# Double-buffered one-hot chunks and relocated tables in the routing part of an attention + MoE kernel, with earlier setup work on the scalar and vector engines

A Trainium2 kernel in raw Bass, reviewed for correctness before it was run.

## The reference

~~~python
import numpy as np
import jax
import jax.numpy as jnp
def _softmax(x, axis=-1):
    return jax.nn.softmax(x, axis=axis)
def _gelu(x):
    return jax.nn.gelu(x, approximate=True)
def _silu(x):
    return jax.nn.silu(x)
def _sigmoid(x):
    return jax.nn.sigmoid(x)
def _layernorm(x, axis=-1, eps=1e-05):
    m = jnp.mean(x, axis=axis, keepdims=True)
    v = jnp.var(x, axis=axis, keepdims=True)
    return (x - m) / jnp.sqrt(v + eps)
def _scatter_add(tgt, idx, src, axis=0):
    return tgt.at[idx].add(src)
def _segment_sum(src, seg, n):
    return jax.ops.segment_sum(src, seg, n)
kernel_name = 'mk_xattn_ffn_d1_seqx_r4_8d4906'
def setup_inputs(seed: int=0):
    np.random.seed(seed)
    _w = jnp.asarray
    def _rec_inputs():
        import jax
        import jax.numpy as jnp
        _rk = jax.random.key(seed)
        x = 0.0002417 + 0.9998 * jax.random.normal(jax.random.fold_in(_rk, 1), (4, 1024, 256), jnp.float32)
        _lenS = 1024 - jax.random.randint(jax.random.fold_in(_rk, 7), (4,), 0, max(1, 1024 // 4) + 1, jnp.int32)
        _lenS2 = 154 - jax.random.randint(jax.random.fold_in(_rk, 8), (4,), 0, max(1, 154 // 4) + 1, jnp.int32)
        _ctx_1024P = jax.random.normal(jax.random.fold_in(_rk, 11), (4, 16, 256), jnp.float32)
        _ctx_1024c = jax.random.dirichlet(jax.random.fold_in(_rk, 511), 0.3 * jnp.ones((16,), jnp.float32), (4, 154))
        _ctx_1024t = jnp.einsum('bsk,bkd->bsd', _ctx_1024c, _ctx_1024P)
        _ctx_1024t = _ctx_1024t * jax.lax.rsqrt(jnp.mean(jnp.square(_ctx_1024t)) + 1e-12) * 0.953939
        ctx_1024 = 7.22013e-05 + 1.00017 * (_ctx_1024t + 0.3 * jax.random.normal(jax.random.fold_in(_rk, 611), (4, 154, 256), jnp.float32))
        return (x, ctx_1024)
    x, ctx_1024 = _rec_inputs()
    def _L0_xattn_setup():
        import jax, jax.numpy as jnp
        import numpy as np
        D_MODEL = 256
        B, S = (4, 512)
        key = jax.random.key(seed)
        ks = jax.random.split(key, 10)
        s = 1.0 / np.sqrt(D_MODEL)
        return {'k': jax.random.normal(ks[0], (B, S, D_MODEL), jnp.float32), 'v': jax.random.normal(ks[1], (B, S, D_MODEL), jnp.float32), 'q': jax.random.normal(ks[2], (B, S, D_MODEL), jnp.float32), 'Wk': jax.random.normal(ks[3], (D_MODEL, D_MODEL), jnp.float32) * s, 'Wv': jax.random.normal(ks[4], (D_MODEL, D_MODEL), jnp.float32) * s, 'bv': jnp.zeros((D_MODEL,), jnp.float32), 'Wq': jax.random.normal(ks[5], (D_MODEL, D_MODEL), jnp.float32) * s, 'bq': jnp.zeros((D_MODEL,), jnp.float32), 'Wo': jax.random.normal(ks[6], (D_MODEL, D_MODEL), jnp.float32) * s, 'bo': jnp.zeros((D_MODEL,), jnp.float32)}
    _L0_xattn_all = _L0_xattn_setup()
    _L0_xattn_in = {k: v for k, v in _L0_xattn_all.items() if k in ('Wk', 'Wv', 'bv', 'Wq', 'bq', 'Wo', 'bo')}
    del _L0_xattn_all
    def _L0_ffn_setup():
        import jax, jax.numpy as jnp
        import numpy as np
        D_MODEL = 256
        N_EXPERTS = 8
        TOP_K = 2
        HIDDEN = 4 * D_MODEL
        key = jax.random.key(seed)
        ks = jax.random.split(key, 6)
        B, S = (2, 512)
        x = jax.random.normal(ks[0], (B, S, D_MODEL), dtype=jnp.float32)
        shared_w1 = jax.random.normal(ks[1], (HIDDEN, D_MODEL), dtype=jnp.float32) * 0.02
        shared_w2 = jax.random.normal(ks[2], (D_MODEL, HIDDEN), dtype=jnp.float32) * 0.02
        experts_w1 = jax.random.normal(ks[3], (N_EXPERTS, HIDDEN, D_MODEL), dtype=jnp.float32) * 0.02
        experts_w2 = jax.random.normal(ks[4], (N_EXPERTS, D_MODEL, HIDDEN), dtype=jnp.float32) * 0.02
        gate_w = jax.random.normal(ks[5], (N_EXPERTS, D_MODEL), dtype=jnp.float32) * 0.02
        return {'x': x, 'shared_w1': shared_w1, 'shared_w2': shared_w2, 'experts_w1': experts_w1, 'experts_w2': experts_w2, 'gate_w': gate_w}
    _L0_ffn_all = _L0_ffn_setup()
    _L0_ffn_in = {k: v for k, v in _L0_ffn_all.items() if k in ('shared_w1', 'shared_w2', 'experts_w1', 'experts_w2', 'gate_w')}
    del _L0_ffn_all
    return {'x': x, 'ctx_1024': ctx_1024, 'L0_xattn_Wk': _L0_xattn_in['Wk'], 'L0_xattn_Wv': _L0_xattn_in['Wv'], 'L0_xattn_bv': _L0_xattn_in['bv'], 'L0_xattn_Wq': _L0_xattn_in['Wq'], 'L0_xattn_bq': _L0_xattn_in['bq'], 'L0_xattn_Wo': _L0_xattn_in['Wo'], 'L0_xattn_bo': _L0_xattn_in['bo'], 'L0_ffn_shared_w1': _L0_ffn_in['shared_w1'], 'L0_ffn_shared_w2': _L0_ffn_in['shared_w2'], 'L0_ffn_experts_w1': _L0_ffn_in['experts_w1'], 'L0_ffn_experts_w2': _L0_ffn_in['experts_w2'], 'L0_ffn_gate_w': _L0_ffn_in['gate_w']}
def reference(x, ctx_1024, L0_xattn_Wk, L0_xattn_Wv, L0_xattn_bv, L0_xattn_Wq, L0_xattn_bq, L0_xattn_Wo, L0_xattn_bo, L0_ffn_shared_w1, L0_ffn_shared_w2, L0_ffn_experts_w1, L0_ffn_experts_w2, L0_ffn_gate_w):
    import jax
    import jax.numpy as jnp
    def _L0_xattn_ref(k, v, q, Wk, Wv, bv, Wq, bq, Wo, bo):
        import jax, jax.numpy as jnp
        import numpy as np
        D_MODEL = 256
        B, S = (4, 512)
        kp = jnp.einsum('bsd,ed->bse', k, Wk)
        vp = jnp.einsum('bsd,ed->bse', v, Wv) + bv
        qp = jnp.einsum('bsd,ed->bse', q, Wq) + bq
        scale = 1.0 / jnp.sqrt(jnp.float32(kp.shape[-1]))
        scores = jnp.einsum('bqd,bkd->bqk', qp, kp) * scale
        probs = jax.nn.softmax(scores, axis=-1)
        ctx = jnp.einsum('bqk,bkd->bqd', probs, vp)
        return jnp.einsum('bqd,ed->bqe', ctx, Wo) + bo
    def _L0_ffn_ref(x, shared_w1, shared_w2, experts_w1, experts_w2, gate_w):
        import jax, jax.numpy as jnp
        import numpy as np
        D_MODEL = 256
        N_EXPERTS = 8
        TOP_K = 2
        HIDDEN = 4 * D_MODEL
        B, S, D = x.shape
        T = B * S
        x_flat = x.reshape(T, D)
        shared = jnp.einsum('td,dh->th', x_flat, shared_w1.T)
        shared = jnp.einsum('th,hd->td', jax.nn.silu(shared), shared_w2.T)
        gate_logits = x_flat @ gate_w.T
        top_k_gates, top_k_idx = jax.lax.top_k(gate_logits, TOP_K)
        top_k_gates = jax.nn.softmax(top_k_gates, axis=1)
        gates = jnp.zeros((T, N_EXPERTS), dtype=x.dtype)
        gates = gates.at[jnp.arange(T)[:, None], top_k_idx].set(top_k_gates)
        h = jnp.einsum('td,ehd->teh', x_flat, experts_w1)
        expert_out = jnp.einsum('teh,edh->ted', jax.nn.silu(h), experts_w2)
        selected = jnp.einsum('ted,te->td', expert_out, gates)
        return (shared + selected).reshape(B, S, D)
    x = x + _L0_xattn_ref(ctx_1024, ctx_1024, _layernorm(x, axis=-1), L0_xattn_Wk, L0_xattn_Wv, L0_xattn_bv, L0_xattn_Wq, L0_xattn_bq, L0_xattn_Wo, L0_xattn_bo)
    x = x + _L0_ffn_ref(_layernorm(x, axis=-1), L0_ffn_shared_w1, L0_ffn_shared_w2, L0_ffn_experts_w1, L0_ffn_experts_w2, L0_ffn_gate_w)
    return x
_drawn_inputs = setup_inputs
def setup_inputs(seed=0):
    import zlib
    import numpy as np
    out = dict(_drawn_inputs(seed))
    spreads = {'L0_xattn_bv': (0.0, 0.1), 'L0_xattn_bq': (0.0, 0.354), 'L0_xattn_bo': (0.0, 0.1)}
    factors = {}
    for name, (base, spread) in spreads.items():
        noise = np.random.default_rng([zlib.crc32(name.encode()), seed]).standard_normal(out[name].shape)
        drawn = base * np.exp(spread * noise) if base else spread * noise
        out[name] = jnp.asarray(drawn.astype(out[name].dtype))
    for name, factor in factors.items():
        out[name] = (out[name] * factor).astype(out[name].dtype)
    return out
~~~

## The kernel before

This version passed the check below.

Parts that the change does not touch are left out, as marked.

~~~python
from contextlib import ExitStack
import concourse.bass as bass
from concourse import mybir
F32 = mybir.dt.float32
F16 = mybir.dt.float16
BF16 = mybir.dt.bfloat16
I32 = mybir.dt.int32
U32 = mybir.dt.uint32
ALU = mybir.AluOpType
ACT = mybir.ActivationFunctionType
AX = mybir.AxisListType
SUM = bass.bass_isa.ReduceOp.add
P = 128
def xattn_moe_kernel(nc, x, ctx_in, Wk, Wv, bv, Wq, bq, Wo, bo, sw1, sw2, ew1, ew2, gate_w, out):
    B, S, D = x.shape
    C = ctx_in.shape[1]
    E, HID, _ = ew1.shape
    KD = D // P
    KH = HID // P
    C2 = C - P
    NT = B * S // P
    JT = S // P
    R = 2 * P
    SHARED = B * S // R
    ROUTED = (2 * B * S + E * (R - 1)) // R
    SH1 = 9
    SH2 = SHARED - SH1
    NF = SHARED + ROUTED
    HALVES = 2 * ROUTED
    BANKS = HID * R // P // 512
    CB = KH // BANKS
    NS = E + 1
    SLOT = 4 * KD * HID
    EPS = 1e-5
    ROW_SCALE_LOG = 11
    ROW_SCALE = float(1 << ROW_SCALE_LOG)
    NEG_SCALE = -float(D) ** -0.5
    LAST = NT - JT
    GROUP = 4
    MOMENT_STEPS = 17
    LN_LAG = 12
    AHEAD = 4
    CONSTANTS = 7
    assert KD == 2 and CB * R == 512 and D * 2 == 512 and NT % 4 == 0
    sb_list = ExitStack()
    with sb_list as es:
        def sb(name, shape, dt):
            return es.enter_context(nc.sbuf_tensor(name, shape, dt))
        def sem(name):
            return es.enter_context(nc.semaphore(name))
        rows_dram = nc.dram_tensor("ln_rows", [NT * P, 2 * D], F16, kind="Internal").ap()
        y_dram = nc.dram_tensor("expert_rows", [ROUTED * R, D], F32, kind="Internal").ap()
# ... lines 53 to 87 left out
        NSL = NS - 1
# ... lines 89 to 107 left out
        bv_c = su[:, o + 898:o + 900]
        u_c = su[:, o + 900:o + 902]
        bo_r = su[0:1, o + 902:o + 1158]
        graw = su[0:E, o + 1158:o + 1158 + D]
        assert o + 1158 + D <= 3 * SLOT // 2
        xn = work[:, 0:512].rearrange("p (u d) -> p u d", u=2)
        xnT = work[:, 512:1024].rearrange("p (u k t) -> p u k t", u=2, k=2)
        sc = work[:, 1024:1024 + 2 * C].rearrange("p (u c) -> p u c", u=2)
        pT = work[:, 1408:1920].rearrange("p (u k t) -> p u k t", u=2, k=2)
        rout = sb("rout", [P, 2048], F32)
        raws = [stage[:, :], rout[:, :]]
        squares = work[:, 4608:5120].bitcast(BF16)
        def ln_buffers(t):
            return (t[:, 0:512].rearrange("p (u d) -> p u d", u=2),
                    t[:, 512:1024].rearrange("p (u k t) -> p u k t", u=2, k=2),
                    t[:, 1024:2048].bitcast(F16).rearrange("p (u d) -> p u d", u=4))
        ln_beside = ln_buffers(work[:, 1920:3968])
        ln_last = ln_buffers(stage[:, :])
        hring = work[:, 0:2048].bitcast(F16).rearrange("p (g s n) -> p g s n", g=BANKS, s=2)
        sring = work[:, 2048:3072].rearrange("p (g n) -> p g n", g=2)
        xT = [work[:, a:a + 512].bitcast(F16).rearrange("p (s k t) -> p s k t", s=2, k=2)
              for a in (4608, 3072)]
        xg = work[:, 4096:4608].bitcast(F16).rearrange("p (h d) -> p h d", h=2)
        ybuf = work[:, 3584:4096]
        def table(i):
            return rout[:, 256 * i:256 * (i + 1)]
        lg, tmp, oh1, oh2, lg2, incl, slotf, rmask = (table(i) for i in range(8))
        def by_token(t):
            return t.rearrange("p (i e) -> p i e", e=E)
        def by_expert(t):
            return t.rearrange("p (e i) -> p e i", e=E)
        nt32 = sb("nt32", [P, 10, NT], F32)
        m1, m2, sel1, sel2, ex, den = (nt32[:, i, :] for i in range(6))
        halff = nt32[:, 6:8, :]
        posf = nt32[:, 8:10, :]
        esm = sb("esm", [P, 6, E], F32)
        cnt_i = sb("cnt_i", [P, E], I32)
        efirst = sb("efirst", [P, E], F32)
        RC = 8
        CHUNKS = 2 * NT // RC
        oh_pos = stage[:, 0:RC * P // 2].bitcast(BF16).rearrange("p (q n) -> p q n", q=RC)
        hw = RC * HALVES // 2
        oh_row = [rout[:, hw * q:hw * (q + 1)].bitcast(BF16).rearrange("p (q n) -> p q n", q=RC)
                  for q in range(2)]
        assert 2 * hw <= 1280 and NT % RC == 0
        tkf = rout[:, 1280:1280 + 2 * HALVES]
        eoh = rout[:, 0:ROUTED * E].rearrange("p (j e) -> p j e", e=E)
        eot = rout[:, 512:512 + ROUTED * E].rearrange("p (j e) -> p j e", e=E)
        ejf = rout[:, 1024:1024 + ROUTED]
        iot = sb("iot", [P, ROUTED], F32)
        ioe = sb("ioe", [P, E], F32)
        grow = stage[:, 0:2048].rearrange("p (u k d) -> p u k d", u=4, k=2)
        ps = [es.enter_context(nc.psum_tensor(f"bank{i}", [P, 512], F32)) for i in range(8)]
        pXT, pSC, pPT, pPV = ps[0:4]
        pW = [ps[4 + q] for q in (0, 1, 2, 0, 1, 2, 0, 1)]
        W_BACK = (2, 2, 5, 3, 3, 3, 3, 3)
        pZT, pLG = ps[7][:, 0:D], ps[7][:, D:D + NT * E]
        pH = [ps[i] for i in range(BANKS)]
        pY, pT16 = ps[4], ps[5][:, :].bitcast(F16).rearrange("p (s k t) -> p s k t", s=2, k=2)
        pPre, pTot, pTok = ps[6], ps[7], ps[6]
        names = """x0 x1 x2 x3 w_in c_in b_in const_ready ones_ready u_ready bv_bc u_bc su_pe su_ev values_ready dchain
            pchain raw_in0 raw_in1 raw_sq all_sq scale_step moment_step scale_ready wt_ps whi wlo xn_done xt_ps
            xnt_done sc_ps sc_sum sc_done exp_done pt_ps ptt_done pv_ps rinv_done x2_done stat_done
            z_done z_hi z_lo zt_ps ztt_done lg_ps rows0 rows1 rows2 rows3 gate_diff gate_exp mask_ready count_ps
            oneh_ready tok_ps routed_ready slots_ready tabs0 rows_in xg_t xt_done h_ps silu_done hi_done lo_done
            y_ps y_done y_store idx_ready grow_in0 grow_in1 grow_in2 grow_in3 comb_part
            comb_done out_st passed""".split()
        sm = {n: sem(n) for n in names}
        raw_in = [sm["raw_in0"], sm["raw_in1"]]
        rows_st = [sm[f"rows{i}"] for i in range(4)]
        grow_in = [sm[f"grow_in{i}"] for i in range(4)]
        block = es.enter_context(nc.Block())
        def alone(eng):
            eng.sem_inc(sm["passed"], 1)
        def combined(m):
            ends = [0] + [min(-(-NT * q // (SH2 - 1)), 2 * (SH1 + q)) for q in range(1, SH2)] + [NT]
            return range(ends[m - 1], ends[m])
        FULL = -(-LN_LAG // JT)
        def of_first(b):
            return isinstance(b, int) and b == 0
        LAST_BANKS = ((4, 5), (6, 7))
        CHOOSE, COUNT, PLACES, ONE_HOT = 10, 12, 13, 15
        TABLES = ONE_HOT + 2 * CHUNKS + 2
        assert TABLES + 3 <= BANKS * SH1
        def last_norm(tau, g):
            z = LAST + BANKS * tau + g - 1
            return z if LAST <= z <= NT else None
        def w1_part(slot_off, s, k, lo, n):
            at = slot_off + (s * KD + k) * HID + lo
            return wflat[:, bass.ds(at, n)]
        def w2_part(slot_off, s, c):
            at = slot_off + 2 * KD * HID + (s * KH + c) * D
            return wflat[:, bass.ds(at, D)]
        def tile_pairs(eng, lo, hi, body):
            if lo % 2 and lo < hi:
                body(lo, 1)
                lo += 1
# ... lines 205 to 214 left out
        def _(sp):
# ... lines 216 to 225 left out
            for b in range(B):
                sp.dma_start(xres[:, b * JT:(b + 1) * JT, :],
                             x[b].rearrange("(p j) d -> p j d", j=JT)).then_inc(sm[f"x{b}"], 16)
            def load_w1(t, src):
                if not isinstance(t, int) or t > 0:
                    sp.wait_ge(sm["wt_ps"], 8 * t - 4)
                sp.dma_start(raws[0].rearrange("p (c d) -> p c d", c=KH), src).then_inc(raw_in[0], 16)
            def load_w2(t, src):
                if not isinstance(t, int) or t > 0:
                    sp.wait_ge(sm["wt_ps"], 8 * t)
                sp.dma_start(raws[1].rearrange("p (a h) -> p a h", a=KD), src).then_inc(raw_in[1], 16)
            load_w1(0, sw1.rearrange("(c p) d -> p c d", p=P))
            load_w2(0, sw2.rearrange("(a p) h -> p a h", p=P))
# ... lines 239 to 263 left out
            def store_y(j, u):
                sp.wait_ge(sm["y_done"], j + SH1 + 1)
                sp.dma_start(y_dram[bass.ds(j * R, R), :].rearrange("(h p) d -> p h d", p=P),
                             ybuf.rearrange("p (h d) -> p h d", h=2)).then_inc(sm["y_store"], 16)
            tile_pairs(sp, 0, ROUTED, store_y)
            for i in range(0, NT, 2):
                sp.wait_ge(sm["comb_done"], i + 2)
                if i // 2 >= SH1:
                    sp.wait_ge(sm["y_done"], ROUTED + i // 2 + 1)
                b, j = i // JT, i % JT
                sp.dma_start(out[b].rearrange("(p j) d -> p j d", j=JT)[:, j:j + 2, :],
# ... lines 275 to 277 left out
        def _(pool):
# ... lines 279 to 302 left out
            def across(t, m):
                pool.wait_ge(sm["raw_sq"], 4 * t + 2 * m + 2)
                if not isinstance(t, int) or t > 0:
                    pool.wait_ge(sm["scale_ready"], 2 * t + m - 1)
                alone(pool)
                pool.partition_all_reduce(asq[:, m, :], psq[:, m, :], P, SUM)\
                    .then_inc(sm["all_sq"], 1)
            def low(z, w):
                pool.wait_ge(sm["z_hi"], z + 1)
# ... lines 312 to 342 left out
            def rows_by_slot(j, u):
                pool.wait_ge(sm["xg_t"], j + SH1)
                alone(pool)
                pool.tensor_copy(idx[:, :], tok[:, bass.ds(2 * j, 2)]).then_inc(sm["idx_ready"], 1)
# ... lines 347 to 368 left out
            back_tile(1)
            pool.wait_ge(sm["y_store"], 16 * ROUTED)
            for m in range(1, SH2):
                if m + 1 < SH2:
# ... lines 373 to 378 left out
        def _(pe):
            pe.wait_ge(sm["const_ready"], 1)
            pe.wait_ge(sm["c_in"], 16 * 2 * B)
            n = [0]
            def bank_read(step):
                batch, part = divmod(step - 9, 3)
                if step < 9:
                    pe.wait_ge(sm["su_ev"], step + 1)
                elif part < 2:
                    pe.wait_ge(sm["su_ev"], 9 + 2 * batch + part + 1)
# ... lines 389 to 435 left out
            for c in range(2):
                pe.matmul(q[:, 0:D], bvbc[:, c, :], woT[:, c, :], start=(c == 0), stop=False)
            pe.matmul(q[:, 0:D], ones_f[0:1, :], bo_r, start=False, stop=True).then_inc(sm["su_pe"], 1)
            for b in range(B):
                q = bank()
# ... lines 441 to 446 left out
                q = bank()
                pe.wait_ge(sm["u_bc"], 1)
                for a in range(KD):
                    last = pe.matmul(q[:, 0:C], ubc[:, a, :], ctxT[:, b, a, :], start=(a == 0), stop=(a == 1))
# ... lines 451 to 491 left out
            def weight_bank(t, g):
                q = pW[g]
                m = g // 4
                if g % 4 == 0:
                    pe.wait_ge(raw_in[m], 16 * t + 16)
                if g >= 3 or not isinstance(t, int) or t > 0:
                    pe.wait_ge(sm["wlo"], 8 * t + g + 1 - W_BACK[g])
# ... lines 499 to 507 left out
            TRANSFERS = ((None, 0, 1), (2, 3, None), (4, 5, None), (6, 7, None))
            def step(i, t, s, b1, b3, beside=lambda place: None):
                start, middle, end = TRANSFERS[s]
                transpose_x(i, s % 2)
# ... lines 512 to 578 left out
            def up(tau, u, g, off):
# ... lines 580 to 582 left out
                if not isinstance(tau, int) or tau > 0:
                    pe.wait_ge(sm["silu_done"], n - BANKS + 1)
                for r in range(CB):
                    c = g * CB + r
# ... lines 587 to 593 left out
            def down(tau, g, off):
                pe.wait_ge(sm["lo_done"], BANKS * tau + g + 1)
                if g == 0 and (not isinstance(tau, int) or tau > 0):
                    pe.wait_ge(sm["y_done"], tau)
# ... lines 598 to 635 left out
            def fixed(tau):
                return 0
            def count():
                mask = slotf[:, 0:128].bitcast(BF16)
                pe.wait_ge(sm["mask_ready"], 1)
                pe.matmul(pPre[:, 0:NT * E], upper[:, :], mask, start=True, stop=True)
                pe.matmul(pTot[:, 0:NT * E], ones_b[:, :], mask, start=True, stop=True)\
                    .then_inc(sm["count_ps"], 1)
            def invert(c):
                pe.wait_ge(sm["oneh_ready"], c + 1)
                for q in range(RC):
                    for h in range(2):
                        last = pe.matmul(pTok[:, h * HALVES:(h + 1) * HALVES], oh_pos[:, q, :],
                                         oh_row[h][:, q, :], start=(c == 0 and q == 0 and h == 0),
                                         stop=(c == CHUNKS - 1 and q == RC - 1), skip_group_check=True)
                last.then_inc(sm["tok_ps"], 1)
            pe.wait_ge(sm["const_ready"], CONSTANTS)
            pe.wait_ge(sm["wlo"], 8 * (NS - 1) + 2)
            transpose_rows(0, 0)
            def beside_first(tau, g):
                if tau == 0 and g < 2:
                    pe.wait_ge(sm["xt_done"], 1)
                    for q in LAST_BANKS[g]:
                        weight_bank(NS - 1, q)
                step = BANKS * tau + g
                if step == COUNT:
                    count()
                c, half = divmod(step - ONE_HOT - 2, 2)
                if half == 0 and 0 <= c < CHUNKS:
                    invert(c)
                z = last_norm(tau, g)
                if z is not None:
                    if z > LAST:
                        logits(z - 1, (z - 1) % 4, ln_last)
                    if z < NT:
                        transpose_z(z, z % 4, ln_last)
            ffn(0, 0, fixed, None, beside=lambda g: beside_first(0, g))
            for tau in range(1, SH1):
                ffn(tau, tau % 2, fixed, fixed, more=tau < SH1 - 1, beside=lambda g: beside_first(tau, g))
            pe.wait_ge(sm["routed_ready"], 1)
            ffn(SH1, SH1 % 2, offset, fixed, late=True)
            tile_pairs(pe, SH1 + 1, SH1 + ROUTED, lambda tau, u: ffn(tau, u, offset, offset))
            tau = SH1 + ROUTED
            ffn(tau, tau % 2, fixed, offset)
            tile_pairs(pe, tau + 1, NF - 1, lambda tau, u: ffn(tau, u, fixed, fixed))
            ffn(NF - 1, (NF - 1) % 2, fixed, fixed, more=False)
            down(NF - 1, 2, 0)
            down(NF - 1, 3, 0)
        @block.scalar
        def _(act):
            def take(step):
                act.wait_ge(sm["su_pe"], step + 1)
                return ps[step % 4]
            for b in range(B):
                q = take(b)
                act.activation(ctxT[:, b, :, :], q[:, :].rearrange("p (k n) -> p k n", k=2)[:, :, 0:C],
                               ACT.Copy).then_inc(sm["su_ev"], 1)
            q = take(4)
            act.activation(woT.rearrange("p c d -> p (c d)"), q[:, :], ACT.Copy).then_inc(sm["su_ev"], 1)
            q = take(5)
            act.activation(fa.rearrange("p c d -> p (c d)"), q[:, :], ACT.Copy).then_inc(sm["su_ev"], 1)
            q = take(6)
            act.activation(u_c, q[:, 0:2], ACT.Copy).then_inc(sm["u_ready"], 1)
            act.activation(gateT[:, :, :].rearrange("p k e -> p (k e)"), q[:, 16:16 + 2 * E], ACT.Copy)\
                .then_inc(sm["su_ev"], 1)
            q = take(7)
            act.activation(fc.rearrange("p c d -> p (c d)"), q[:, :], ACT.Copy).then_inc(sm["su_ev"], 1)
            q = take(8)
            act.activation(cbs, q[:, 0:D], ACT.Copy).then_inc(sm["su_ev"], 1)
            for b in range(B):
                q = take(9 + 3 * b)
                act.activation(ktn[:, b, :, :], q[:, :].rearrange("p (k n) -> p k n", k=2)[:, :, 0:C],
                               ACT.Copy, scale=NEG_SCALE).then_inc(sm["su_ev"], 1)
                q = take(10 + 3 * b)
                act.activation(biasn[:, b, :], q[:, 0:C], ACT.Copy, scale=NEG_SCALE).then_inc(sm["su_ev"], 1)
            def x_to_sbuf(i, u):
                act.wait_ge(sm["xt_ps"], i + 1)
                if not isinstance(i, int) or i >= 2:
                    act.wait_ge(sm["sc_ps"], i - 1)
                act.activation(xnT[:, u, :, :].rearrange("p k t -> p (k t)"), pXT[:, 0:D], ACT.Copy)\
                    .then_inc(sm["xnt_done"], 1)
            def exponentials(i, u, r):
                act.wait_ge(sm["sc_done"], i + 1)
                act.activation(sc[:, u, :], sc[:, u, :], ACT.Exp, bias=negmax[:, u:u + 1], scale=-1.0,
                               accum_out=rowsum[:, r:r + 1]).then_inc(sm["exp_done"], 1)
            def p_to_sbuf(i, u):
                act.wait_ge(sm["pt_ps"], i + 1)
                if not isinstance(i, int) or i >= 2:
                    act.wait_ge(sm["pv_ps"], i - 1)
                act.activation(pT[:, u, 0, :], pPT[:, 0:P], ACT.Copy).then_inc(sm["ptt_done"], 1)
                act.activation(pT[0:C2, u, 1, :], pPT[0:C2, P:2 * P], ACT.Copy).then_inc(sm["ptt_done"], 1)
            def weight_high(t, g):
                m, q = g // 4, pW[g]
                if g % 4 == 0:
                    act.wait_ge(sm["scale_ready"], 2 * t + m + 1)
                act.wait_ge(sm["wt_ps"], 8 * t + g + 1)
                alone(act)
                at = t * SLOT + (m * 2 * KD * HID) + (g % 4) * 512
                act.activation(wflat[:, bass.ds(at, 512)], q[:, :], ACT.Copy,
                               scale=wscale[:, m, bass.ds(t, 1)]).then_inc(sm["whi"], 1)
            def raw_squares(t, m, h):
                n = 4 * t + 2 * m + h
                act.wait_ge(raw_in[m], 16 * t + 16)
                if not isinstance(t, int) or t > 0:
                    act.wait_ge(sm["all_sq"], 2 * t + m - 1)
                if not isinstance(t, int) or n > 0:
                    act.wait_ge(sm["raw_sq"], n)
                act.activation(squares, raws[m][:, h * 1024:(h + 1) * 1024], ACT.Square,
                               accum_out=psq[:, m, h:h + 1]).then_inc(sm["raw_sq"], 1)
            def high(z, w, bufs):
                act.wait_ge(sm["z_done"], z + 1)
                act.wait_ge(rows_st[w % 4], 4 * (AHEAD + z - w % 4))
                act.activation(bufs[2][:, w % 4, 0:D], bufs[0][:, w % 2, :], ACT.Copy).then_inc(sm["z_hi"], 1)
            def z_to_sbuf(z, w, bufs):
                act.wait_ge(sm["zt_ps"], AHEAD + z + 1)
                act.wait_ge(sm["lg_ps"], AHEAD + z - 1)
                act.activation(bufs[1][:, w % 2, :, :].rearrange("p k t -> p (k t)"), pZT, ACT.Copy)\
                    .then_inc(sm["ztt_done"], 1)
            def att(i, b, j):
                one = not isinstance(i, int)
                s = j % 4
                t, tp = b * (JT // 4) + j // 4, b * (JT // 4) + (j - 1) // 4
                z = i - LN_LAG
                if one or i < NT:
# ... lines 760 to 762 left out
                if one or 0 <= i - 1 < NT:
                    exponentials(i - 1, (s - 1) % 2, (s - 1) % 4)
                if (one or i < NT or s < 2) and s % 2 == 1:
                    raw_squares(t + s // 2, 1 - s // 2, 1)
                if one or z >= 0:
                    high(z, s, ln_beside)
                if one or 0 <= i - 2 < NT:
                    p_to_sbuf(i - 2, s % 2)
                if one or i < NT:
                    weight_high(t, 2 * s)
                if one or z >= 0:
                    z_to_sbuf(z, s, ln_beside)
                if (one or i < NT or s < 2) and s % 2 == 0:
                    raw_squares(t + s // 2, 1 - s // 2, 0)
            act.sem_inc(sm["ztt_done"], AHEAD)
            for h in range(2):
                raw_squares(0, 0, h)
            for i in range(FULL * JT):
                att(i, i // JT, i % JT)
            with act.Fori(FULL, B) as b:
                for j in range(JT):
                    att(b * JT + j, b, j)
            for j in range(4):
                att(NT + j, B, j)
                if j == 2:
                    act.wait_ge(sm["sc_ps"], NT)
                for g in ((), (), (0, 1, 2), (3,))[j]:
                    weight_high(NS - 1, g)
            act.wait_ge(sm["x2_done"], NT)
            def hidden(tau, u, beside=lambda g: None):
                for g in range(BANKS):
                    n = BANKS * tau + g
                    act.wait_ge(sm["h_ps"], n + 1)
                    if not isinstance(tau, int) or n >= 2:
# ... lines 797 to 801 left out
                    if not isinstance(tau, int) or tau > 0:
                        act.wait_ge(sm["y_ps"], n - BANKS + 1)
                    alone(act)
                    act.activation(hring[:, g, 0, :], sring[:, g % 2, :], ACT.Copy,
                                   scale=tab[:, 1, bass.ds(tau, 1)]).then_inc(sm["hi_done"], 1)
                    beside(g)
            def beside_first(tau, g):
                if tau == 0 and g < 2:
                    for q in LAST_BANKS[g]:
                        weight_high(NS - 1, q)
                z = last_norm(tau, g)
                if z is not None and z < NT:
                    high(z, z % 4, ln_last)
                    z_to_sbuf(z, z % 4, ln_last)
# ... lines 816 to 827 left out
        def _(dve):
# ... lines 829 to 833 left out
            def moment_step(q, at, n, target, linked):
# ... lines 835 to 860 left out
                else:
                    linked(dve.scalar_tensor_tensor(out=b if q < MOMENT_STEPS - 1 else y, in0=a, scalar=1.5,
                                                    in1=b, op0=ALU.add, op1=ALU.mult))
            def row(i):
                return xres[:, bass.ds(i, 1), :].rearrange("p a d -> p (a d)")
            dve.memset(ones_f, 1.0).then_inc(sm["ones_ready"], 1)
            dve.wait_ge(sm["ones_ready"], 1)
            dve.wait_ge(sm["b_in"], 64)
            link(dve.tensor_scalar(bvbc[:, 0, :], ones_f, bv_c[:, 0:1], None, ALU.mult))
            dve.tensor_scalar(bvbc[:, 1, :], ones_f, bv_c[:, 1:2], None, ALU.mult).then_inc(sm["bv_bc"], 1)
            for i in range(NT):
                if i % JT == 0:
                    dve.wait_ge(sm[f"x{i // JT}"], 16)
                last = dve.bn_stats(stats[:, i, :], xres[:, i, :])
            link(last)
            dve.wait_ge(sm["u_ready"], 1)
            link(dve.tensor_scalar(ubc[:, 0, :], ones_f, u_c[:, 0:1], None, ALU.mult))
            dve.tensor_scalar(ubc[:, 1, :], ones_f, u_c[:, 1:2], None, ALU.mult).then_inc(sm["u_bc"], 1)
            for q in range(MOMENT_STEPS):
                moment_step(q, 0, NT, 1.0, link)
            for b in range(B):
                dve.wait_ge(sm["su_pe"], 9 + 3 * b + 3)
                q = ps[(11 + 3 * b) % 4]
                dve.wait_ge(sm["su_ev"], 9)
                link(dve.tensor_tensor(vct[:, b, 0, :], q[:, 0:D], cbs, ALU.add))
                dve.tensor_tensor(vct[0:C2, b, 1, :], q[0:C2, D:2 * D], cbs[0:C2, :], ALU.add)\
                    .then_inc(sm["values_ready"], 1)
            def scale(t, m):
                dve.wait_ge(sm["all_sq"], 2 * t + m + 1)
                q = 3 * (2 * t + m)
                dve.tensor_tensor(norm2[:, 0:1], asq[:, m, 0:1], asq[:, m, 1:2], ALU.add)\
# ... lines 892 to 956 left out
            def att(i, b, j):
# ... lines 958 to 966 left out
                if one or i >= LN_LAG:
                    dve.wait_ge(sm["moment_step"], MOMENT_STEPS * (b * (JT // GROUP) + j // GROUP - 2))
                    second_norm(i - LN_LAG, s, ln_beside)
                if s % 2 == 0:
# ... lines 971 to 1018 left out
            dve.wait_ge(sm["z_lo"], AHEAD + LAST)
            dve.wait_ge(sm["raw_sq"], 4 * NS)
            rows_to_sbuf(0, 0)
            dve.wait_ge(sm["moment_step"], MOMENT_STEPS * (NT // GROUP - 1))
            dve.wait_ge(sm["const_ready"], CONSTANTS)
            def hidden_low(tau, g):
                dve.wait_ge(sm["hi_done"], BANKS * tau + g + 1)
                dve.scalar_tensor_tensor(out=hring[:, g, 1, :], in0=sring[:, g % 2, :],
                                         scalar=tab[:, 1, bass.ds(tau, 1)], in1=hring[:, g, 0, :],
                                         op0=ALU.mult, op1=ALU.subtract).then_inc(sm["lo_done"], 1)
            def add_shared(i, tau):
                dve.wait_ge(sm["y_ps"], BANKS * tau + BANKS)
                two = xres[:, bass.ds(2 * i, 2), :].rearrange("p a d -> p (a d)")
                dve.scalar_tensor_tensor(out=two, in0=pY[:, :], scalar=inv2[:, 0:1], in1=two,
# ... lines 1033 to 1037 left out
            def expert_rows(tau):
                dve.wait_ge(sm["y_ps"], BANKS * tau + BANKS)
                if not isinstance(tau, int) or tau > SH1:
                    dve.wait_ge(sm["y_store"], 16 * (tau - SH1))
                dve.tensor_scalar(ybuf, pY[:, :], tab[:, 2, bass.ds(tau, 1)], None, ALU.mult)\
                    .then_inc(sm["y_done"], 1)
# ... lines 1044 to 1056 left out
            def beside_first(tau, g):
                step = BANKS * tau + g
                if step < 2:
                    for q in LAST_BANKS[g]:
                        weight_low(NS - 1, q)
                if step == 0:
                    second_norm(LAST, 0, ln_last)
                if step in (1, 2, 3):
                    for q in range(6 * (step - 1), min(6 * step, MOMENT_STEPS)):
                        group_moment(NT // GROUP - 1, q)
                if step == 3:
                    dve.wait_ge(sm["moment_step"], MOMENT_STEPS * (NT // GROUP))
                if step in (CHOOSE, CHOOSE + 1):
                    choose(step - CHOOSE)
                if step in (PLACES, PLACES + 1):
                    places(step - PLACES)
                c, half = divmod(step - ONE_HOT, 2)
                if 0 <= c < CHUNKS:
                    one_hot(c, half)
                if step == TABLES - 1:
                    slot_rows()
                if TABLES <= step < TABLES + 3:
                    (tile_weights, tile_scales, gate_weights)[step - TABLES]()
                z = last_norm(tau, g)
                if z is not None and z < NT:
                    if z + 1 < NT:
                        second_norm(z + 1, (z + 1) % 4, ln_last)
                    low(z, z % 4, ln_last)
            def over_experts(t):
                return t.rearrange("p (i a) -> p i a", a=1).to_broadcast([P, NT, E])
            def choose(k):
                first = efirst[:, :].rearrange("p (a e) -> p a e", a=1).to_broadcast([P, NT, E])
                if k == 0:
                    dve.wait_ge(sm["lg_ps"], AHEAD + NT)
                    link(dve.tensor_copy(lg, pLG))
# ... lines 1092 to 1095 left out
                link(dve.tensor_reduce(sel, by_token(tmp), AX.X, ALU.max))
                link(dve.tensor_tensor(by_token(oh), by_token(tmp), over_experts(sel), ALU.is_equal))
                if k == 0:
                    link(dve.scalar_tensor_tensor(out=lg2, in0=oh, scalar=-3.0e38, in1=lg,
# ... lines 1100 to 1107 left out
            def places(part):
# ... lines 1109 to 1124 left out
                link(dve.tensor_tensor(slotf, slotf, pPre[:, 0:NT * E], ALU.add))
                link(dve.tensor_tensor(by_expert(slotf), by_expert(slotf),
                                       base.rearrange("p (e a) -> p e a", a=1).to_broadcast([P, E, NT]),
                                       ALU.add))
            def split_places():
                for k, oh in enumerate((oh1, oh2)):
                    link(dve.tensor_tensor(by_token(tmp), by_token(oh),
                                           slotf.rearrange("p (e i) -> p i e", e=E), ALU.mult))
                    link(dve.tensor_reduce(posf[:, k, :], by_token(tmp), AX.X, ALU.add))
                pair = lg2[:, 0:2 * NT].bitcast(U32).rearrange("p (k i) -> p k i", k=2)
                link(dve.tensor_copy(slot_u[:, :, :], posf))
                link(dve.tensor_scalar(pair, slot_u[:, :, :], 7, None, ALU.logical_shift_right))
                link(dve.tensor_copy(halff, pair))
                link(dve.tensor_scalar(pair, slot_u[:, :, :], P - 1, None, ALU.bitwise_and))
                link(dve.tensor_copy(posf, pair))
            def one_hot(c, half):
                k, i0 = c * RC // NT, c * RC % NT
                def spread(t, w):
                    return t.rearrange("p (q a) -> p q a", a=1).to_broadcast([P, RC, w])
                if half == 0:
                    if c:
                        dve.wait_ge(sm["tok_ps"], c)
                    link(dve.tensor_tensor(oh_pos, iota_b[:, :].rearrange("p (a n) -> p a n", a=1)
                                           .to_broadcast([P, RC, P]), spread(posf[:, k, i0:i0 + RC], P),
                                           ALU.is_equal))
                    link(dve.tensor_tensor(oh_row[0], iota_b[:, 0:HALVES].rearrange("p (a n) -> p a n", a=1)
                                           .to_broadcast([P, RC, HALVES]),
                                           spread(halff[:, k, i0:i0 + RC], HALVES), ALU.is_equal))
                else:
                    link(dve.tensor_scalar(oh_row[1], oh_row[0], iota_p[:, 0:1], None, ALU.mult))
                    dve.tensor_tensor(oh_row[0], oh_row[0], spread(iot[:, i0:i0 + RC], HALVES), ALU.mult)\
                        .then_inc(sm["oneh_ready"], 1)
            def slot_rows():
                dve.wait_ge(sm["tok_ps"], CHUNKS)
                link(dve.tensor_copy(tkf, pTok[:, 0:2 * HALVES]))
                dve.scalar_tensor_tensor(out=tok[:, :], in0=tkf[:, 0:HALVES], scalar=float(P),
                                         in1=tkf[:, HALVES:2 * HALVES], op0=ALU.mult, op1=ALU.add)\
                    .then_inc(sm["slots_ready"], 1)
            def routed_tiles(t):
                return t.rearrange("p (j a) -> p j a", a=1).to_broadcast([P, ROUTED, E])
            def experts(t):
                return t.rearrange("p (a e) -> p a e", a=1).to_broadcast([P, ROUTED, E])
            def tile_weights():
                cinc = esm[:, 2, :]
                link(dve.tensor_tensor(eoh, routed_tiles(iot[:, :]), experts(cinc), ALU.is_ge))
                link(dve.tensor_reduce(ejf, eoh, AX.X, ALU.add))
                link(dve.tensor_scalar(ejf, ejf, float(E - 1), None, ALU.min))
                link(dve.tensor_scalar(woff[:, SH1:SH1 + ROUTED], ejf, 1.0, float(SLOT), ALU.add, ALU.mult))
                link(dve.tensor_tensor(eoh, experts(ioe[:, :]), routed_tiles(ejf), ALU.is_equal))
            def tile_scales():
                for q, src in enumerate((inv1, hsc, inv2)):
                    link(dve.tensor_tensor(eot, eoh, experts(src[:, 1:NS]), ALU.mult))
                    link(dve.tensor_reduce(tab[:, q, SH1:SH1 + ROUTED], eot, AX.X, ALU.add))
                dve.sem_inc(sm["routed_ready"], 1)
            def gate_weights():
                dve.wait_ge(sm["gate_exp"], 1)
                link(dve.tensor_scalar(den, ex, 1.0, None, ALU.add))
                link(dve.reciprocal(gates[:, 0, :], den))
                link(dve.tensor_tensor(gates[:, 1, :], ex, gates[:, 0, :], ALU.mult))
            for tau in range(SH1):
                ffn(tau, tau % 2, front if tau else None, more=tau < SH1 - 1,
                    beside=lambda g: beside_first(tau, g))
            rows_to_sbuf(SH1, SH1 % 2)
            ffn(SH1, SH1 % 2, front)
            tile_pairs(dve, SH1 + 1, SH1 + ROUTED, lambda tau, u: ffn(tau, u, expert_rows))
            def combine(i):
# ... lines 1191 to 1210 left out
_INS = ['x', 'ctx_1024', 'L0_xattn_Wk', 'L0_xattn_Wv', 'L0_xattn_bv', 'L0_xattn_Wq', 'L0_xattn_bq',
        'L0_xattn_Wo', 'L0_xattn_bo', 'L0_ffn_shared_w1', 'L0_ffn_shared_w2', 'L0_ffn_experts_w1',
        'L0_ffn_experts_w2', 'L0_ffn_gate_w']
_OUTS = [((4, 1024, 256), 'float32')]
def kernel(**inputs):
# ... lines 1216 to 1221 left out
    for name in _INS:
        a = _np.ascontiguousarray(inputs[name])
        arrays[f"in_{name}_dram"] = a
        args.append(nc.dram_tensor(f"in_{name}_dram", a.shape, _mybir.dt.from_np(a.dtype), kind="ExternalInput").ap())
    for i, (shape, dtype) in enumerate(_OUTS):
        dt = _mybir.dt.from_np(_np.dtype(dtype))
        args.append(nc.dram_tensor(f"out_{i}_dram", shape, dt, kind="ExternalOutput").ap())
# ... lines 1229 to 1233 left out
~~~

## The change

The change shortens the routing section that runs beside the first shared FFN tiles. Two sets of one-hot operands let the vector engine build chunk c+1 while the tensor engine consumes chunk c, and the small integer operands become bf16. The tile-to-expert tables move into `stage`, so they no longer wait for the last inversion. In setup, the first weight squares and the `ubc` broadcast are issued earlier to fill idle time.

~~~diff
--- before.py
+++ after.py
@@ -135,26 +135,28 @@
         def by_token(t):
             return t.rearrange("p (i e) -> p i e", e=E)
         def by_expert(t):
             return t.rearrange("p (e i) -> p e i", e=E)
-        nt32 = sb("nt32", [P, 10, NT], F32)
+        nt32 = sb("nt32", [P, 8, NT], F32)
         m1, m2, sel1, sel2, ex, den = (nt32[:, i, :] for i in range(6))
-        halff = nt32[:, 6:8, :]
-        posf = nt32[:, 8:10, :]
+        posf = nt32[:, 6:8, :]
+        half_b = sb("half_b", [P, 2, NT], BF16)
+        place_b = sb("place_b", [P, 2, NT], BF16)
         esm = sb("esm", [P, 6, E], F32)
         cnt_i = sb("cnt_i", [P, E], I32)
         efirst = sb("efirst", [P, E], F32)
         RC = 8
         CHUNKS = 2 * NT // RC
-        oh_pos = stage[:, 0:RC * P // 2].bitcast(BF16).rearrange("p (q n) -> p q n", q=RC)
+        oh_pos = [stage[:, RC * P // 2 * u:RC * P // 2 * (u + 1)].bitcast(BF16)
+                  .rearrange("p (q n) -> p q n", q=RC) for u in range(2)]
         hw = RC * HALVES // 2
-        oh_row = [rout[:, hw * q:hw * (q + 1)].bitcast(BF16).rearrange("p (q n) -> p q n", q=RC)
-                  for q in range(2)]
-        assert 2 * hw <= 1280 and NT % RC == 0
+        oh_row = [[rout[:, hw * q:hw * (q + 1)].bitcast(BF16).rearrange("p (q n) -> p q n", q=RC)
+                   for q in (2 * u, 2 * u + 1)] for u in range(2)]
+        assert 4 * hw <= 1280 and NT % RC == 0
         tkf = rout[:, 1280:1280 + 2 * HALVES]
-        eoh = rout[:, 0:ROUTED * E].rearrange("p (j e) -> p j e", e=E)
-        eot = rout[:, 512:512 + ROUTED * E].rearrange("p (j e) -> p j e", e=E)
-        ejf = rout[:, 1024:1024 + ROUTED]
+        eoh = stage[:, 1024:1024 + ROUTED * E].rearrange("p (j e) -> p j e", e=E)
+        eot = stage[:, 1344:1344 + ROUTED * E].rearrange("p (j e) -> p j e", e=E)
+        ejf = stage[:, 1664:1664 + ROUTED]
         iot = sb("iot", [P, ROUTED], F32)
         ioe = sb("ioe", [P, E], F32)
         grow = stage[:, 0:2048].rearrange("p (u k d) -> p u k d", u=4, k=2)
         ps = [es.enter_context(nc.psum_tensor(f"bank{i}", [P, 512], F32)) for i in range(8)]
@@ -185,11 +187,11 @@
         FULL = -(-LN_LAG // JT)
         def of_first(b):
             return isinstance(b, int) and b == 0
         LAST_BANKS = ((4, 5), (6, 7))
-        CHOOSE, COUNT, PLACES, ONE_HOT = 10, 12, 13, 15
-        TABLES = ONE_HOT + 2 * CHUNKS + 2
-        assert TABLES + 3 <= BANKS * SH1
+        CHOOSE, COUNT, PLACES, ONE_HOT = 10, 13, 14, 16
+        TABLES = ONE_HOT + 2 * CHUNKS
+        assert TABLES + 3 < BANKS * SH1
         def last_norm(tau, g):
             z = LAST + BANKS * tau + g - 1
             return z if LAST <= z <= NT else None
         def w1_part(slot_off, s, k, lo, n):
@@ -644,10 +646,10 @@
             def invert(c):
                 pe.wait_ge(sm["oneh_ready"], c + 1)
                 for q in range(RC):
                     for h in range(2):
-                        last = pe.matmul(pTok[:, h * HALVES:(h + 1) * HALVES], oh_pos[:, q, :],
-                                         oh_row[h][:, q, :], start=(c == 0 and q == 0 and h == 0),
+                        last = pe.matmul(pTok[:, h * HALVES:(h + 1) * HALVES], oh_pos[c % 2][:, q, :],
+                                         oh_row[c % 2][h][:, q, :], start=(c == 0 and q == 0 and h == 0),
                                          stop=(c == CHUNKS - 1 and q == RC - 1), skip_group_check=True)
                 last.then_inc(sm["tok_ps"], 1)
             pe.wait_ge(sm["const_ready"], CONSTANTS)
             pe.wait_ge(sm["wlo"], 8 * (NS - 1) + 2)
@@ -659,9 +661,9 @@
                         weight_bank(NS - 1, q)
                 step = BANKS * tau + g
                 if step == COUNT:
                     count()
-                c, half = divmod(step - ONE_HOT - 2, 2)
+                c, half = divmod(step - ONE_HOT - 3, 2)
                 if half == 0 and 0 <= c < CHUNKS:
                     invert(c)
                 z = last_norm(tau, g)
                 if z is not None:
@@ -682,8 +684,17 @@
             down(NF - 1, 2, 0)
             down(NF - 1, 3, 0)
         @block.scalar
         def _(act):
+            def raw_squares(t, m, h):
+                n = 4 * t + 2 * m + h
+                act.wait_ge(raw_in[m], 16 * t + 16)
+                if not isinstance(t, int) or t > 0:
+                    act.wait_ge(sm["all_sq"], 2 * t + m - 1)
+                if not isinstance(t, int) or n > 0:
+                    act.wait_ge(sm["raw_sq"], n)
+                act.activation(squares, raws[m][:, h * 1024:(h + 1) * 1024], ACT.Square,
+                               accum_out=psq[:, m, h:h + 1]).then_inc(sm["raw_sq"], 1)
             def take(step):
                 act.wait_ge(sm["su_pe"], step + 1)
                 return ps[step % 4]
             for b in range(B):
@@ -702,8 +713,11 @@
             act.activation(fc.rearrange("p c d -> p (c d)"), q[:, :], ACT.Copy).then_inc(sm["su_ev"], 1)
             q = take(8)
             act.activation(cbs, q[:, 0:D], ACT.Copy).then_inc(sm["su_ev"], 1)
             for b in range(B):
+                if b == B - 1:
+                    for h in range(2):
+                        raw_squares(0, 0, h)
                 q = take(9 + 3 * b)
                 act.activation(ktn[:, b, :, :], q[:, :].rearrange("p (k n) -> p k n", k=2)[:, :, 0:C],
                                ACT.Copy, scale=NEG_SCALE).then_inc(sm["su_ev"], 1)
                 q = take(10 + 3 * b)
@@ -732,17 +746,8 @@
                 alone(act)
                 at = t * SLOT + (m * 2 * KD * HID) + (g % 4) * 512
                 act.activation(wflat[:, bass.ds(at, 512)], q[:, :], ACT.Copy,
                                scale=wscale[:, m, bass.ds(t, 1)]).then_inc(sm["whi"], 1)
-            def raw_squares(t, m, h):
-                n = 4 * t + 2 * m + h
-                act.wait_ge(raw_in[m], 16 * t + 16)
-                if not isinstance(t, int) or t > 0:
-                    act.wait_ge(sm["all_sq"], 2 * t + m - 1)
-                if not isinstance(t, int) or n > 0:
-                    act.wait_ge(sm["raw_sq"], n)
-                act.activation(squares, raws[m][:, h * 1024:(h + 1) * 1024], ACT.Square,
-                               accum_out=psq[:, m, h:h + 1]).then_inc(sm["raw_sq"], 1)
             def high(z, w, bufs):
                 act.wait_ge(sm["z_done"], z + 1)
                 act.wait_ge(rows_st[w % 4], 4 * (AHEAD + z - w % 4))
                 act.activation(bufs[2][:, w % 4, 0:D], bufs[0][:, w % 2, :], ACT.Copy).then_inc(sm["z_hi"], 1)
@@ -774,10 +779,8 @@
                     z_to_sbuf(z, s, ln_beside)
                 if (one or i < NT or s < 2) and s % 2 == 0:
                     raw_squares(t + s // 2, 1 - s // 2, 0)
             act.sem_inc(sm["ztt_done"], AHEAD)
-            for h in range(2):
-                raw_squares(0, 0, h)
             for i in range(FULL * JT):
                 att(i, i // JT, i % JT)
             with act.Fori(FULL, B) as b:
                 for j in range(JT):
@@ -871,12 +874,14 @@
             for i in range(NT):
                 if i % JT == 0:
                     dve.wait_ge(sm[f"x{i // JT}"], 16)
                 last = dve.bn_stats(stats[:, i, :], xres[:, i, :])
+                if i == JT - 1:
+                    dve.wait_ge(sm["u_ready"], 1)
+                    link(dve.tensor_scalar(ubc[:, 0, :], ones_f, u_c[:, 0:1], None, ALU.mult))
+                    dve.tensor_scalar(ubc[:, 1, :], ones_f, u_c[:, 1:2], None, ALU.mult)\
+                        .then_inc(sm["u_bc"], 1)
             link(last)
-            dve.wait_ge(sm["u_ready"], 1)
-            link(dve.tensor_scalar(ubc[:, 0, :], ones_f, u_c[:, 0:1], None, ALU.mult))
-            dve.tensor_scalar(ubc[:, 1, :], ones_f, u_c[:, 1:2], None, ALU.mult).then_inc(sm["u_bc"], 1)
             for q in range(MOMENT_STEPS):
                 moment_step(q, 0, NT, 1.0, link)
             for b in range(B):
                 dve.wait_ge(sm["su_pe"], 9 + 3 * b + 3)
@@ -1072,12 +1077,15 @@
                     places(step - PLACES)
                 c, half = divmod(step - ONE_HOT, 2)
                 if 0 <= c < CHUNKS:
                     one_hot(c, half)
-                if step == TABLES - 1:
+                if step == TABLES:
+                    tile_weights()
+                if step == TABLES + 1:
+                    tile_scales()
+                if step == TABLES + 2:
                     slot_rows()
-                if TABLES <= step < TABLES + 3:
-                    (tile_weights, tile_scales, gate_weights)[step - TABLES]()
+                    gate_weights()
                 z = last_norm(tau, g)
                 if z is not None and z < NT:
                     if z + 1 < NT:
                         second_norm(z + 1, (z + 1) % 4, ln_last)
@@ -1133,27 +1141,28 @@
                     link(dve.tensor_reduce(posf[:, k, :], by_token(tmp), AX.X, ALU.add))
                 pair = lg2[:, 0:2 * NT].bitcast(U32).rearrange("p (k i) -> p k i", k=2)
                 link(dve.tensor_copy(slot_u[:, :, :], posf))
                 link(dve.tensor_scalar(pair, slot_u[:, :, :], 7, None, ALU.logical_shift_right))
-                link(dve.tensor_copy(halff, pair))
+                link(dve.tensor_copy(half_b[:, :, :], pair))
                 link(dve.tensor_scalar(pair, slot_u[:, :, :], P - 1, None, ALU.bitwise_and))
-                link(dve.tensor_copy(posf, pair))
+                link(dve.tensor_copy(place_b[:, :, :], pair))
             def one_hot(c, half):
                 k, i0 = c * RC // NT, c * RC % NT
+                row = oh_row[c % 2]
                 def spread(t, w):
                     return t.rearrange("p (q a) -> p q a", a=1).to_broadcast([P, RC, w])
                 if half == 0:
-                    if c:
-                        dve.wait_ge(sm["tok_ps"], c)
-                    link(dve.tensor_tensor(oh_pos, iota_b[:, :].rearrange("p (a n) -> p a n", a=1)
-                                           .to_broadcast([P, RC, P]), spread(posf[:, k, i0:i0 + RC], P),
+                    if c >= 2:
+                        dve.wait_ge(sm["tok_ps"], c - 1)
+                    link(dve.tensor_tensor(oh_pos[c % 2], iota_b[:, :].rearrange("p (a n) -> p a n", a=1)
+                                           .to_broadcast([P, RC, P]), spread(place_b[:, k, i0:i0 + RC], P),
                                            ALU.is_equal))
-                    link(dve.tensor_tensor(oh_row[0], iota_b[:, 0:HALVES].rearrange("p (a n) -> p a n", a=1)
+                    link(dve.tensor_tensor(row[0], iota_b[:, 0:HALVES].rearrange("p (a n) -> p a n", a=1)
                                            .to_broadcast([P, RC, HALVES]),
-                                           spread(halff[:, k, i0:i0 + RC], HALVES), ALU.is_equal))
+                                           spread(half_b[:, k, i0:i0 + RC], HALVES), ALU.is_equal))
                 else:
-                    link(dve.tensor_scalar(oh_row[1], oh_row[0], iota_p[:, 0:1], None, ALU.mult))
-                    dve.tensor_tensor(oh_row[0], oh_row[0], spread(iot[:, i0:i0 + RC], HALVES), ALU.mult)\
+                    link(dve.tensor_scalar(row[1], row[0], iota_p[:, 0:1], None, ALU.mult))
+                    dve.tensor_tensor(row[0], row[0], spread(iota_b[:, i0:i0 + RC], HALVES), ALU.mult)\
                         .then_inc(sm["oneh_ready"], 1)
             def slot_rows():
                 dve.wait_ge(sm["tok_ps"], CHUNKS)
                 link(dve.tensor_copy(tkf, pTok[:, 0:2 * HALVES]))
~~~

## The check

The check is the build for the chip, then a run in the instruction-level simulator with its race detector on. The run must end, and the outputs must be finite and agree with the reference within bounds. The ways it can end:

A. it passes
B. a data race: two accesses to the same memory (SBUF, PSUM or DRAM) that nothing orders, a PSUM bank conflict among them
C. a semaphore race: a wait that different increments can meet, or an increment or clear that is not ordered with a wait and can change what the wait sees
D. deadlock or hang: instructions wait on each other for ever, whether the build finds the cycle, the simulator stops, or the run times out
E. NaN or inf turns up in an output or on the way
F. wrong values: finite, but they differ from the reference by more than the check allows
G. a read of memory that was never written or still holds another tile's data, or an access out of bounds
H. the build refuses the kernel: no space, an operand or instruction that the hardware rules do not allow, or a check of the builder such as low-precision accumulation
I. the chip stops the program with an error

## The review, before the run

Sizes: NT=32, JT=8, ROUTED=39, HALVES=78, CHUNKS=8, hw=312, BANKS·SH1=36, LAST=24. The new steps are COUNT 13, PLACES 14–15, ONE_HOT 16 and TABLES 32.

**One-hot ping-pong: safe.** `oh_row` occupies `rout` 0:1248 and `tkf` occupies 1280:1436. `oh_pos` occupies `stage` 0:1024. Chunk c reuses the buffers of chunk c−2. `dve.wait_ge(sm["tok_ps"], c - 1)` means inversions 0..c−2 have finished, which is the right count. `oh_row[1]` overwrites parts of `oh1`, `oh2` and `lg2`, whose last shown readers are in `split_places`, earlier on the same engine and linked.

**`stage` 512:1024: safe.** This was the transposed buffer of `ln_last`, written by ACT and read by the logits matmuls. `choose(0)` waits `lg_ps` ≥ AHEAD+NT, so those reads are over.

**Steps and progress: safe.** PE runs `invert(c)` at step 19+2c, and DVE finishes chunk c at 17+2c. DVE's reuse wait at 16+2c needs the PE work of step 15+2c. The last inversion is at step 33 and `slot_rows` waits for it at 34. Counting is at 13 and its first reader at 14. No cycle appears. `gate_weights` moves from step 35 to 34, which should not block ACT from producing `gate_exp`.

**Dtypes: safe.** Places reach 127, halves 77 and tile numbers 31, all exact in bf16. `iota_b` has 128 columns and is indexed to 32. `nt32` shrinks by 256 bytes per partition, and the two new bf16 tiles use 256.

**Earlier squares: safe as shown.** `raw_squares(0, 0, h)` waits only on the first weight DMA, and on its own previous increment for h=1. The order of `raw_sq` increments is unchanged. `squares` lies in `work`, and no setup user of that range is shown.

**Earlier `ubc`: safe.** `u_ready` comes from setup step 6, which needs nothing that DVE does after i=7. The final `link(last)` still precedes the moments.

**PSUM: safe.** `pTok` shares bank 6 with `pPre`. PE overwrites it only after `oneh_ready`, which follows DVE's reads.

**Relocated tables: least trust.** `eoh` is now `stage` 1024:1336, `eot` 1344:1656 and `ejf` 1664:1703. The same columns are the hi/lo row ring of `ln_last`, `t[:, 1024:2048].bitcast(F16)`, with 256 fp32 columns per slot. Slot 0 is 1024:1280, slot 1 is 1280:1536 and slot 2 is 1536:1792.

Row tiles z=28, 29 and 30 are the last occupants of those slots, and DMAs to `rows_dram` read them out. DVE's first `eoh` write at step 32 therefore needs those stores to be complete.

The only shown wait on the stores is `act.wait_ge(rows_st[w % 4], 4 * (AHEAD + z - w % 4))`. For z=28 it asks for 128, which covers the store of z=24. Completion of z=28 would be 144, and no ACT wait asks for that. DVE's `lg_ps`, `z_hi`, `hi_done` and `tok_ps` waits order compute on the slots, not the outgoing DMA.

The routed gather must wait for all rows, but it follows `slots_ready`, which DVE now posts at step 34, after both table functions. The front shared tiles load rows 0..17 only, so a load that implies 144 before step 32 is unlikely. Waiting for every row before tile 0 would deadlock, because z=24..31 is computed beside those tiles.

The DMA page of the Trainium skill gives the completion semaphore as the ordering a kernel author has. About two dozen steps of elapsed time probably keep the values right, but that is not an order. The old tables were in `rout`, behind the last inversion, and never met these stores. An omitted wait on another engine could still close this.

Chances: A 0.34, B 0.52, C 0.02, D 0.04, E 0.01, F 0.03, G 0.02, H 0.02, I 0.00.

Forecast: B

## The result

The version failed with a data race.

~~~text
RaceCondition: Single-core race (core 0)
WRITE(stage) without proper synchronization with prior op READ(stage) that updates rows0 to 144, but this WRITE only waited on rows0 >= 128. The prior op is SDMA packets on HWDGE queue of SP (qSPDynamicHW) engines 0,1,2,3,4,5,6,7,8,9,10,11,12,13,14,15 (#66 on engine 0).
Prior Instruction I-178 :  SP DMACopy wait:S[z_lo]>=33 out=[dt.float16@ln_rows_set+1835008:[[512, 128], [1, 512]]] in=[dt.float16@stage_set+2048:[[4096, 128], [1, 512]]] queue=qSPDynamicHW mode=Copy oob_is_err=True cce_op=AluOpType.bypass single_packet=False ant_dge_precooked=True  update:S[rows0]+=16
Current Instruction I-8141 : DVE TensorTensor out=[dt.float32@stage_set+1024:[[2048, 128], [1, 312]]] in=[dt.float32@iot_set:[[39, 128], [1, 39], [0, 8]], dt.float32@esm_set+16:[[48, 128], [0, 39], [1, 8]]] op=AluOpType.is_ge  update:S[dchain]++1
~~~

## The repair

A later version passed the same check. Against the failing version:

~~~diff
--- before.py
+++ after.py
@@ -786,18 +786,19 @@
                 for j in range(JT):
                     att(b * JT + j, b, j)
             for j in range(4):
                 att(NT + j, B, j)
                 if j == 2:
                     act.wait_ge(sm["sc_ps"], NT)
                 for g in ((), (), (0, 1, 2), (3,))[j]:
                     weight_high(NS - 1, g)
             act.wait_ge(sm["x2_done"], NT)
+            act.activation(rowsum[:, 0:1], identf[:, 0:1], ACT.Silu)
             def hidden(tau, u, beside=lambda g: None):
                 for g in range(BANKS):
                     n = BANKS * tau + g
                     act.wait_ge(sm["h_ps"], n + 1)
                     if not isinstance(tau, int) or n >= 2:
                         act.wait_ge(sm["lo_done"], n - 1)
                     alone(act)
                     act.activation(sring[:, g % 2, :], pH[g][:, :], ACT.Silu,
                                    scale=tab[:, 0, bass.ds(tau, 1)]).then_inc(sm["silu_done"], 1)
@@ -1169,18 +1170,20 @@
                 dve.scalar_tensor_tensor(out=tok[:, :], in0=tkf[:, 0:HALVES], scalar=float(P),
                                          in1=tkf[:, HALVES:2 * HALVES], op0=ALU.mult, op1=ALU.add)\
                     .then_inc(sm["slots_ready"], 1)
             def routed_tiles(t):
                 return t.rearrange("p (j a) -> p j a", a=1).to_broadcast([P, ROUTED, E])
             def experts(t):
                 return t.rearrange("p (a e) -> p a e", a=1).to_broadcast([P, ROUTED, E])
             def tile_weights():
                 cinc = esm[:, 2, :]
+                for q in range(4):
+                    dve.wait_ge(rows_st[q], 4 * (AHEAD + NT))
                 link(dve.tensor_tensor(eoh, routed_tiles(iot[:, :]), experts(cinc), ALU.is_ge))
                 link(dve.tensor_reduce(ejf, eoh, AX.X, ALU.add))
                 link(dve.tensor_scalar(ejf, ejf, float(E - 1), None, ALU.min))
                 link(dve.tensor_scalar(woff[:, SH1:SH1 + ROUTED], ejf, 1.0, float(SLOT), ALU.add, ALU.mult))
                 link(dve.tensor_tensor(eoh, experts(ioe[:, :]), routed_tiles(ejf), ALU.is_equal))
             def tile_scales():
                 for q, src in enumerate((inv1, hsc, inv2)):
                     link(dve.tensor_tensor(eot, eoh, experts(src[:, 1:NS]), ALU.mult))
                     link(dve.tensor_reduce(tab[:, q, SH1:SH1 + ROUTED], eot, AX.X, ALU.add))
~~~

## Which parts matter

Each of these was run through the same check:

- only the part of the repair at lines 795 to 795 (from `def hidden(tau, u, beside=lambda g: None):`) of the failing version: failed with a data race, as before
- only the part of the repair at lines 1178 to 1178 (from `link(dve.tensor_tensor(eoh, routed_tiles(iot[:, :]), experts(cinc), AL`) of the failing version: passed the check

## Why

**The fault.** The change moves the tile-to-expert tables out of `rout`:

`eoh = stage[:, 1024:1024 + ROUTED * E].rearrange("p (j e) -> p j e", e=E)`

`eot` and `ejf` follow at columns 1344 and 1664. With ROUTED=39 and E=8 the three tables cover `stage` 1024:1336, 1344:1656 and 1664:1703.

Those columns already have a user. `ln_last = ln_buffers(stage[:, :])` places a ring of fp16 rows at `t[:, 1024:2048].bitcast(F16)`. It has four slots of 256 fp32 columns: slot 0 is 1024:1280, slot 1 is 1280:1536 and slot 2 is 1536:1792. SP stores each finished row from this ring to `rows_dram` by DMA.

**The tool's two instructions.**
- The prior read is an SP copy from `stage_set+2048` in fp16 elements, which is fp32 column 1024, or slot 0. Its destination offset 1835008, divided by 512 elements per row, is row 3584, so this is row tile 28. Its wait `z_lo>=33` is AHEAD+28+1.
- The write goes to `stage_set+1024`, 312 columns wide, with `is_ge`. That is the first line of `tile_weights`, writing `eoh`.

**The count.** ACT's `high` waits `rows_st[w % 4]` for `4 * (AHEAD + z - w % 4)`. For z=28 that is 4·(4+28)=128, the value left by the store of tile 24, the slot's previous row. The store of tile 28 takes `rows0` to 144. The message gives exactly these two numbers. The 128 most plausibly reaches DVE through ACT's wait and the semaphores after it, since the printed DVE instruction carries no wait of its own.

**The order of events.** `last_norm` gives z=28 at step 28−23=5, and `tile_weights` runs at step TABLES=16+2·8=32. By the step order the store can be issued long before the write. No wait shown at or before step 32 asks for its completion. The old tables lay in `rout`, outside this ring.

`eoh` also reaches slot 1 (tile 29). `eot` touches slots 1 and 2, and `ejf` lies in slot 2 (tile 30). The report names only slot 0, so the same gap on slots 1 and 2 is read from the code.

**The repair.** Before the first table write, `tile_weights` gains

`for q in range(4):`
`    dve.wait_ge(rows_st[q], 4 * (AHEAD + NT))`

The target is 4·36=144, the value after the last store from each slot. DVE now cannot write the tables into the ring until all four final stores are complete. This is a cure, because it adds the missing completion wait. `tile_scales` is later on the same engine, so the same wait covers `eot`.

The runs of the parts decide it: this wait alone passed. The added `act.activation(rowsum[:, 0:1], identf[:, 0:1], ACT.Silu)` alone failed with a data race, as before, so it is no part of the cure.

**Not settled.** No table touches slot 3 (1792:2048), so the wait for q=3 looks unnecessary for this overlap; leaving it out was not run. The cost in time of the wait is not shown.

## On a chip

The hazard is real on a chip: if a row store were still reading when DVE wrote the tables, table bytes could go to `rows_dram` in place of normalised rows, and later tiles read those rows. The DMA page of the Trainium skill says the completion semaphore is the ordering a kernel has, and no wait shown before the table write asked for this store's completion. For tile 28 some 27 steps lie between the step that readies the store and the overwrite, so damage may be rare; no chip run is shown.

## The review in hindsight

The review found the fault and chose the right letter. The deciding step was to compare the new table columns with the `ln_last` view of `stage`. That gave "Slot 0 is 1024:1280", and the review then asked who still reads those bytes.

It then separated compute order from DMA order: "DVE's `lg_ps`, `z_hi`, `hi_done` and `tok_ps` waits order compute on the slots, not the outgoing DMA." Its numbers, 128 waited for and 144 needed for z=28, are the ones the tool printed.

It also tried to close the suspicion through the gather's wait for all rows. It rejected that because the gather follows `slots_ready`, which is posted at step 34, after the tables are written at steps 32 and 33.

The 0.34 left on a pass allowed for a wait in the omitted lines, which was a fair reservation.

## What to carry to other kernels

When a scratch buffer moves, list every other view of its new columns, and include DMAs that read the buffer out or fill it as well as the engines that compute on it. For each such DMA, find the wait that requires its full increment, and check that no other DMA in flight on that semaphore can fill the count before this one has landed. A ring's reuse wait covers a slot's earlier occupants but not its last one, so check what orders the last occupant of each slot before the memory gets a new use. Many steps between issue and overwrite are not an order.
